# A change to a kernel

A Trainium2 kernel in raw Bass. Each change is traced through the code before it is run; then its result is given, and at the end why.

## The inputs

From the reference program:

~~~python
kernel_name = 'mk_flamingo_gated_d1_seqx_r4_84b567'
~~~

The reference program's inputs, by name, type and shape:

~~~text
x: float32 [32, 256, 256]
ctx_1024: float32 [32, 77, 256]
mask_BxS2_ik0: int32 [32, 77]
g_xattn: float32 [1]
g_ffn: float32 [1]
L0_xattn_Wq: float32 [256, 256]
L0_xattn_bq: float32 [256]
L0_xattn_Wk: float32 [256, 256]
L0_xattn_bk: float32 [256]
L0_xattn_Wv: float32 [256, 256]
L0_xattn_bv: float32 [256]
L0_xattn_Wfc: float32 [256, 256]
L0_xattn_bfc: float32 [256]
L0_ffn_gate_kernel: float32 [256, 8]
L0_ffn_w0_kernel: float32 [8, 256, 512]
L0_ffn_w1_kernel: float32 [8, 256, 512]
L0_ffn_wo_kernel: float32 [8, 512, 256]
~~~

## The kernel

This version passes the check below. Parts that the changes do not touch are left out, as marked.

~~~python
from contextlib import ExitStack
import concourse.bass as bass
from concourse import mybir
F32 = mybir.dt.float32
BF16 = mybir.dt.bfloat16
F32R = mybir.dt.float32r
I32 = mybir.dt.int32
U32 = mybir.dt.uint32
ALU = mybir.AluOpType
ACT = mybir.ActivationFunctionType
AX_X = mybir.AxisListType.X
P = 128
EPS = 1e-5
MASKED = -1e10
TOP_K = 2
ROW = 2
def flamingo_gated_layer(nc, x, ctx_in, mask, g_xattn, g_ffn, Wq, bq, Wk, bk, Wv, bv, Wfc, bfc,
                         gate_kernel, w0, w1, wo, out):
    B, S, D = x.shape
    K2 = ctx_in.shape[1]
    HD = 16
    H = D // HD
    QT = S // P
    NT = B * QT
    DC = D // P
    E, _, F = w0.shape
# ... lines 27 to 39 stand in the diff
    VW = HD + 1
    T_GROUPS = [(0, 4), (4, 8), (8, CH)]
    REGION = NT + 1
    MOE_T = NT * TOP_K + E - 1
    SPARE = MOE_T - NT * TOP_K
# ... lines 45 to 55 left out
    with ExitStack() as ctx, ExitStack() as attention:
        memory = ctx
        def sb(name, shape, dt=F32):
            return memory.enter_context(nc.sbuf_tensor(name, shape, dt))
# ... lines 60 to 77 left out
        wT = {n: sb(f"{n}T", [P, DC, D]) for n in ("wk", "wq", "wv", "wfc")}
        gate_sb = sb("gate_sb", [P, DC, E])
        bias = sb("bias", [P, 3, DC])
# ... lines 81 to 83 left out
        upper = sb("upper", [P, P], BF16)
        ones = sb("ones", [P, P], BF16)
# ... lines 86 to 90 left out
        own = sb("own", [P, HC])
# ... lines 92 to 105 left out
        xb = sb("xb", [P, 2, QT, D])
        xg = sb("xg", [P, 2, QT, D])
        cb = sb("cb", [K2, 2, D])
        xn = sb("xn", [P, QT, D])
        xnT = sb("xnT", [P, DC, S])
        ctxT = sb("ctxT", [P, DC, K2])
        vparts = sb("vparts", [K2, 3, D], BF16)
        vrest = sb("vrest", [K2, D])
# ... lines 114 to 120 stand in the diff
        prob = sb("prob", [P, 2, CH * P])
        probT = sb("probT", [P, CH, P])
        mx = sb("mx", [P, 2, H])
        neg_mx = sb("neg_mx", [P, 2, H - S_FULL * HB])
        rden = sb("rden", [P, H])
# ... lines 126 to 128 left out
        st1 = sb("st1", [P, QT, 6])
        mv1 = sb("mv1", [P, QT, 2])
# ... lines 131 to 141 left out
        xn2T = sb("xn2T", [P, DC, P])
        logit = sb("logit", [P, E])
# ... lines 144 to 147 left out
        chosen_any = sb("chosen_any", [P, E], BF16)
# ... lines 149 to 152 left out
        pos = sb("pos", [P, E])
        base = sb("base", [P, E])
# ... lines 155 to 165 left out
        tile_i = sb("tile_i", [P, MOE_T], I32)
        tile_f = sb("tile_f", [P, MOE_T])
        past = sb("past", [P, MOE_T, E])
        texp = sb("texp", [P, MOE_T])
        texp2 = sb("texp2", [P, MOE_T])
        tblk = sb("tblk", [P, MOE_T])
        raw = sb("raw", [P, 4, DC, D])
        mask_sb = prob[:].rearrange("p t n -> p (t n)").bitcast(I32)[:, 0:B * K2]
        attention.close()
# ... lines 175 to 185 stand in the diff
        x1_out, pad_out, scattered = [sem("x1_out0"), sem("x1_out1")], sem("pad_out"), [sem(f"scattered{j}") for j in range(4)]
        iota_done, ident_done, dv_const = sem("iota_done"), sem("ident_done"), sem("dv_const")
        wT_ps, wT_sb, tanh_done, valid_done = sem("wT_ps"), sem("wT_sb"), sem("tanh_done"), sem("valid_done")
        stat1, mvar1, eps1, rstd1, xn_done = sem("stat1"), sem("mvar1"), sem("eps1"), sem("rstd1"), sem("xn_done")
        xg_done, kbd_done, mrow_done = sem("xg_done"), sem("kbd_done"), sem("mrow_done")
        ctxT_ps, ctxT_sb, xT_ps, xT_sb = sem("ctxT_ps"), sem("ctxT_sb"), sem("xT_ps"), sem("xT_sb")
        k_ps, k_sb, q_ps, q_sb, v_ps, v_sb = (sem(n) for n in ("k_ps", "k_sb", "q_ps", "q_sb", "v_ps", "v_sb"))
        q_lo, k_raw, k_hi = sem("q_lo"), sem("k_raw"), sem("k_hi")
# ... lines 194 to 196 left out
        s_ps, s_max, s_sub, p_done = sem("s_ps"), sem("s_max"), sem("s_sub"), sem("p_done")
        s_neg, s_heads = sem("s_neg"), sem("s_heads")
        t_ps, t_sb, o_ps, o_rec, o_sb = sem("t_ps"), sem("t_sb"), sem("o_ps"), sem("o_rec"), sem("o_sb")
        oT_ps, oT_sb, y_ps, x1_done = sem("oT_ps"), sem("oT_sb"), sem("y_ps"), sem("x1_done")
        stat2, mvar2, eps2, rstd2, xn2_done = sem("stat2"), sem("mvar2"), sem("eps2"), sem("rstd2"), sem("xn2_done")
        n2T_ps, n2T_sb, g_ps, r_ps = sem("n2T_ps"), sem("n2T_sb"), sem("g_ps"), sem("r_ps")
        l_cp, l_max, l_idx, l_idf, l_oh, l_any, gap_done = (
            sem(n) for n in ("l_cp", "l_max", "l_idx", "l_idf", "l_oh", "l_any", "gap_done"))
        egap_done, w_sum, w_rec, w_one, w_done = (sem(n) for n in ("egap_done", "w_sum", "w_rec", "w_one", "w_done"))
        pos_done, base_done, pick_done, slotf_done, slot_done = (
            sem(n) for n in ("pos_done", "base_done", "pick_done", "slotf_done", "slot_done"))
        row_copy, row_id = sem("row_copy"), sem("row_id")
        passed = {e.engine: sem(f"passed{n}") for n, e in enumerate((nc.sync, nc.gpsimd, nc.vector))}
        tab, tab_done = sem("tab"), sem("tab_done")
# ... lines 211 to 217 stand in the diff
        PEELED = 2
        def batches(eng, body):
            for b in range(PEELED * UNR):
# ... lines 221 to 226 left out
        def tiles(eng, body, n=MOE_T, unroll=4):
# ... lines 228 to 236 left out
        def known(v, least):
            return not isinstance(v, int) or v >= least
        def below(v, end):
            return not isinstance(v, int) or v < end
        def after(eng, *waits):
            for done, v in waits:
                eng.wait_ge(done, v)
            if waits:
                eng.sem_inc(passed[eng.engine], 1)
# ... lines 246 to 252 left out
        def _(sp):
            def load_batch(b, u):
                sp.dma_start(xb[:, u], x_t[b] if isinstance(b, int) else x_t[bass.ds(b, 1)].rearrange("o p t d -> p (o t) d")).then_inc(x_in[u], 16)
                sp.dma_start(cb[:, u], ctx_in[b] if isinstance(b, int) else ctx_in[bass.ds(b, 1)].rearrange("o k d -> k (o d)")).then_inc(ctx_in_s[u], 16)
            sp.dma_start(xb[:, 0], x_t[0]).then_inc(x_in[0], 16)
            sp.dma_start(cb[:, 0], ctx_in[0]).then_inc(ctx_in_s[0], 16)
            for n, w in enumerate((Wk, Wq, Wv, Wfc)):
# ... lines 260 to 265 stand in the diff
            for s in range(SPARE):
                t0 = (E * REGION + s) * P
                sp.dma_start(routed[t0:t0 + P, :], pad_rows[:]).then_inc(pad_out, 16)
            def load_piece(q):
                for n, w in enumerate((w0, w1)):
                    rows_ = w.rearrange("e k f -> (e k) f")
                    sp.dma_start(w_raw[:, n], rows_[bass.ds(q * P, P), :]).then_inc(raw_w, 16)
                rows_ = wo.rearrange("e k d -> (e k) d")
                src = rows_[bass.ds(q * 2 * P, 2 * P), :].rearrange("(o p) d -> p o d", o=2)
                sp.dma_start(w_raw[:, 2].rearrange("p (o d) -> p o d", o=2), src).then_inc(raw_w, 16)
            def store_piece(q):
                sp.wait_ge(w_lo, FR * (q + 1))
                dst = split_w[q] if isinstance(q, int) else split_w[bass.ds(q, 1)].rearrange("o p n -> p (o n)")
                sp.dma_start(dst, w_part[:].rearrange("p s r f -> p (s r f)").bitcast(F32)).then_inc(split_out, 16)
            def fetch_part(q, part):
                if q or part:
                    sp.wait_ge(w_in, 16 * (2 * q + part))
                sp.dma_start(w_all[:, q, part].rearrange("p r f -> p (r f)").bitcast(F32), split_w[q][:, part * QW:(part + 1) * QW]).then_inc(w_in, 16)
            load_piece(0)
            def store_x1(i, slot_):
                sp.wait_ge(x1_done, i + 1)
                dst = out[i * P:(i + 1) * P, :] if isinstance(i, int) else out[bass.ds(i * P, P), :]
                sp.dma_start(dst, x1[:, slot_]).then_inc(x1_out[slot_], 16)
            def batch(b, u, n):
# ... lines 290 to 300 left out
                if early:
                    sp.wait_ge(split_out, 16 * (LOOPS - 1))
# ... lines 303 to 312 left out
            sp.wait_ge(pad_out, 16 * (1 + E + SPARE))
            for done in x1_out:
                sp.wait_ge(done, 16 * B)
            for done in (*scattered, tab_done):
                sp.wait_ge(done, 32 * NT // 4 if done is not tab_done else 1)
            for done in et_in:
                sp.wait_ge(done, 16)
            sp.wait_ge(split_out, 16 * NQ)
# ... lines 321 to 324 left out
        def _(gp):
# ... lines 326 to 329 left out
            gp.iota(head_i[:], [[P, CH], [-K2, H]], base=0, channel_multiplier=1).then_inc(iota_done, 1)
            gp.iota(own_i[:], [[-HD, HC]], base=0, channel_multiplier=1).then_inc(iota_done, 1)
            gp.iota(token_i[:], [[P, NT]], base=0, channel_multiplier=1).then_inc(iota_done, 1)
            gp.iota(expert_i[:], [[0, 2], [1, E]], base=0, channel_multiplier=0).then_inc(iota_done, 1)
            gp.iota(tile_i[:], [[1, MOE_T]], base=0, channel_multiplier=0).then_inc(iota_done, 1)
            gp.iota(pad_i[:], [[0, 1]], base=NT * P, channel_multiplier=1).then_inc(iota_done, 1)
            gp.memset(upper[:], 1.0).then_inc(iota_done, 1)
            gp.wait_ge(iota_done, N_IOTA)
            gp.affine_select(out=upper[:], in_=upper[:], compare_op=ALU.is_gt, fill=0.0, base=0,
                             pattern=[[1, P]], channel_multiplier=-1).then_inc(ident_done, 1)
            def rstd_1(b):
                after(gp, (mvar1, QT * (b + 1)))
                gp.tensor_scalar(ve1[:], mv1[:, :, 1], EPS, 1.0, ALU.add, ALU.mult).then_inc(eps1, 1)
                gp.tensor_scalar(neg1[:], mv1[:, :, 0], 0.0, -1.0, ALU.add, ALU.mult).then_inc(eps1, 1)
                if known(b, 1):
                    gp.wait_ge(xn_done, QT * b)
                gp.wait_ge(eps1, 2 * (b + 1))
                gp.tensor_tensor(rs1[:], ve1[:], half_neg[:], ALU.pow).then_inc(neg1_done, 1)
# ... lines 348 to 359 stand in the diff
                    gp.wait_ge(x1_done, QT * (b - 1))
                for t in range(QT):
                    gp.tensor_tensor(xg[:, u, t], xb[:, u, t], bfc_rows[:], ALU.add).then_inc(xg_done, 1)
# ... lines 363 to 368 left out
            def rstd_2(i):
                after(gp, (mvar2, i + 1))
                gp.tensor_scalar(ve2[:], mv2[:, 1:2], EPS, 1.0, ALU.add, ALU.mult).then_inc(eps2, 1)
                gp.tensor_scalar(neg2[:], mv2[:, 0:1], 0.0, -1.0, ALU.add, ALU.mult).then_inc(eps2, 1)
# ... lines 373 to 377 left out
                gp.tensor_tensor(shift2[:], neg2[:], rs2[:], ALU.mult).then_inc(rstd2, 1)
            def number_rows(i, u4):
                after(gp, (xn2_done, i + 1))
                gp.tensor_copy(rows[:, u4, :, D], token_id[:, bass.ds(i, 1)].to_broadcast([P, TOP_K])).then_inc(row_id, 1)
            def weigh(i, u4):
                after(gp, (egap_done, i + 1))
                gp.tensor_scalar(wsum[:], egap[:], 1.0, 1.0, ALU.add, ALU.mult).then_inc(w_sum, 1)
# ... lines 385 to 387 left out
                gp.tensor_tensor(rows[:, u4, 0, D + 1:D + 2], wrec[:], tanhg[:, 1:2], ALU.mult).then_inc(w_one, 1)
                gp.wait_ge(w_one, i + 1)
                gp.tensor_tensor(rows[:, u4, 1, D + 1:D + 2], rows[:, u4, 0, D + 1:D + 2], egap[:], ALU.mult).then_inc(w_done, 1)
# ... lines 391 to 398 left out
            def batch(b, u, n):
                more, more2 = below(b, B - 1), below(b, B - 2)
# ... lines 401 to 432 left out
            def load_rows(t, u):
                if known(t, 2):
                    after(gp, (etT_ps, t - 1), (eid_done, 2 * (t - 1)))
                r = gp.value_load(tblk_i[0:1, bass.ds(t, 1)], min_val=0, max_val=E * REGION + SPARE - 1)
                gp.dma_start(et[:, u % 2], routed[bass.ds(r * P, P), :]).then_inc(et_in[u % 2], 16)
            def add_rows(t, u):
                after(gp, (ey_done, t + 1), (eid_done, 2 * (t + 1)), *([(added, 16 * t)] if known(t, 1) else []))
                gp.indirect_dma_start(out=out, out_offset=bass.IndirectOffsetOnAxis(ap=eid[:, u:u + 1], axis=0),
                                      in_=ey[:, u % 2, :], in_offset=None, compute_op=ALU.add).then_inc(added, 16)
# ... lines 442 to 444 left out
            gp.wait_ge(pad_out, 16 * (1 + E + SPARE))
            for done in scattered:
                gp.wait_ge(done, 32 * NT // 4)
# ... lines 448 to 457 stand in the diff
            gp.wait_ge(added, 16 * MOE_T)
        @block.scalar
        def _(act):
            act.dma_start(mask_sb, mask.rearrange("b k -> (b k)").rearrange("(o n) -> o n", o=1).to_broadcast([P, B * K2])).then_inc(mask_in, 16)
            act.dma_start(gates[:, 0:1], gx.to_broadcast([P, 1])).then_inc(gates_in, 16)
# ... lines 463 to 476 stand in the diff
                if known(b, 1):
                    act.wait_ge(v_nat, b)
                act.copy(ctxT[:].rearrange("p c k -> p (c k)"), psK[:, 0:DC * K2]).then_inc(ctxT_sb, 1)
            def norm_1(b, u):
# ... lines 481 to 483 left out
                for t in range(QT):
                    act.activation(xn[:, t], xb[:, u, t], ACT.Identity, bias=shift1[:, t:t + 1], scale=rs1[:, t:t + 1]).then_inc(xn_done, 1)
            def x_evac(b):
                act.wait_ge(xT_ps, b + 1)
                act.copy(xnT[:].rearrange("p c s -> p (c s)"), psA[:]).then_inc(xT_sb, 1)
            def q_evac(b, u):
                act.wait_ge(q_ps, b + 1)
                for a in range(DC):
                    act.activation(qT[:, u, 0, a], psA[:, a * S:(a + 1) * S], ACT.Identity, bias=bias[:, 0, a:a + 1]).then_inc(q_sb, 1)
            def t_evac(i, g):
# ... lines 494 to 497 left out
                act.copy(probT[:, c0:c1].rearrange("p c q -> p (c q)"), psT[:, 0:(c1 - c0) * P]).then_inc(t_sb, 1)
            def exp_scores(i, t):
                act.wait_ge(s_neg, i + 1)
                for j, h in enumerate(range(S_FULL * HB, H)):
                    act.activation(prob[:, t, h * K2:(h + 1) * K2], psS[:, S_FULL, j * K2:(j + 1) * K2], ACT.Exp,
                                   bias=neg_mx[:, t, j:j + 1], scale=scale).then_inc(s_heads, 1)
                act.wait_ge(s_sub, i + 1)
                shifted = prob[:, t, 0:S_FULL * HB * K2]
                act.activation(shifted, shifted, ACT.Exp, scale=scale).then_inc(p_done, 1)
            def norm_2(i, t, u4, n):
                act.wait_ge(rstd2, i + 1)
                if known(n, 1):
                    act.wait_ge(scattered[u4], 32 * n)
                act.activation(rows[:, u4, 0, 0:D], x1[:, t], ACT.Identity, bias=shift2[:], scale=rs2[:]).then_inc(xn2_done, 1)
# ... lines 512 to 522 stand in the diff
                    act.wait_ge(w_done, i)
                act.activation(egap[:], gap[:], ACT.Exp).then_inc(egap_done, 1)
            def o_evac(i):
                act.wait_ge(oT_ps, i + 1)
                for c in range(DC):
                    act.activation(onT[:, c], psY[:, c * P:(c + 1) * P], ACT.Identity, bias=bias[:, 2, c:c + 1]).then_inc(oT_sb, 1)
            def split_high(q, r):
# ... lines 530 to 532 left out
                act.copy(w_part[:, 0, r], w_raw[:, r]).then_inc(w_hi, 1)
            def copy_row(i, u4):
                act.wait_ge(xn2_done, i + 1)
                act.copy(rows[:, u4, 1, 0:D], rows[:, u4, 0, 0:D]).then_inc(row_copy, 1)
            def v_first(b):
                act.wait_ge(v_nat, b + 1)
                act.copy(vparts[:, 0], psA[0:K2, 0:D]).then_inc(v_part, 1)
# ... lines 540 to 549 left out
            def batch(b, u, n):
                more, more2 = below(b, B - 1), below(b, B - 2)
                for t in range(QT):
# ... lines 553 to 562 left out
                    if t == 1 and more2:
# ... lines 564 to 566 left out
                    if known(i, 2):
                        n2_evac(i - 2)
                    if t == 0 or more:
# ... lines 570 to 576 stand in the diff
                        x_evac(b + 2)
                    if t == 0 and more:
                        v_first(b + 1)
                    if t == 0 or more:
                        t_evac(i + 1, 0)
                    if t == 0 and more2:
                        ctx_evac(b + 2)
            batches(act, batch)
            o_evac(NT - 1)
            exp_gap(NT - 3)
# ... lines 587 to 598 stand in the diff
                act.wait_ge(etT_ps, t + 1)
                act.copy(etT[:, u % 2, 0].rearrange("p c q -> p (c q)"), psG[:, 0:D]).then_inc(etT_hi, 1)
            def silu(t, u):
# ... lines 602 to 604 left out
                act.activation(hs[:], banks4[:, u % 2], ACT.Silu).then_inc(hs_done, 1)
            def g_evac(t):
# ... lines 607 to 609 left out
                act.copy(hgT[:, 0].rearrange("p c q -> p (c q)"), psT[:]).then_inc(hgT_hi, 1)
            def y_evac(t, u):
# ... lines 612 to 614 left out
                act.activation(ey[:, u % 2], psB[:, 0:D], ACT.Copy, scale=ewt[:, u:u + 1]).then_inc(ey_done, 1)
# ... lines 616 to 625 left out
            g_evac(MOE_T - 1)
            y_evac(MOE_T - 1, (MOE_T - 1) % 4)
        @block.vector
        def _(dve):
            dve.memset(half_neg[:], -0.5).then_inc(half_done, 1)
            dve.memset(pad_rows[:, 0:D], 0.0).then_inc(dv_const, 1)
# ... lines 632 to 638 stand in the diff
                if known(b, 1):
                    dve.wait_ge(rstd1, b)
                for t in range(QT):
                    dve.bn_stats(st1[:, t], xb[:, u, t]).then_inc(stat1, 1)
                after(dve, (stat1, QT * (b + 1)))
                for t in range(QT):
# ... lines 645 to 648 left out
            dve.tensor_copy(pad_rows[:, D:D + 1], pad_i[:]).then_inc(valid_done, 1)
            dve.tensor_copy(token_id[:], token_i[:]).then_inc(valid_done, 1)
            dve.tensor_copy(expert_f[:], expert_i[:]).then_inc(valid_done, 1)
            dve.tensor_copy(tile_f[:], tile_i[:]).then_inc(valid_done, 1)
            dve.tensor_copy(head_f[:], head_i[:]).then_inc(valid_done, 1)
            dve.tensor_copy(own_f[:], own_i[:]).then_inc(valid_done, 1)
            dve.wait_ge(valid_done, 11)
            dve.tensor_scalar(head_lt[:], head_f[:], K2 - 0.5, None, ALU.is_lt).then_inc(valid_done, 1)
            dve.tensor_scalar(own_lt[:], own_f[:], HD - 0.5, None, ALU.is_lt).then_inc(valid_done, 1)
            dve.tensor_scalar(region0[:], expert_f[:, 0], float(REGION * P), None, ALU.mult).then_inc(valid_done, 1)
            dve.tensor_scalar(base[:], expert_f[:, 0], float(REGION * P), None, ALU.mult).then_inc(valid_done, 1)
            dve.wait_ge(valid_done, 15)
# ... lines 661 to 669 stand in the diff
            dve.tensor_scalar(valid[:], mask_sb, 0, None, ALU.not_equal).then_inc(valid_done, 1)
            dve.tensor_scalar(masked[:], mask_sb, 0, MASKED / scale, ALU.is_equal, ALU.mult).then_inc(valid_done, 1)
# ... lines 672 to 682 stand in the diff
            def q_low(b, u):
                dve.wait_ge(q_sb, DC * (b + 1))
                for a in range(DC):
                    biased_low(qT[:, u, 1, a], psA[:, a * S:(a + 1) * S], bias[:, 0, a:a + 1], qT[:, u, 0, a]).then_inc(q_lo, 1)
# ... lines 687 to 693 stand in the diff
            def k_split(b, part):
                dve.wait_ge(k_raw, DC * (b + 1))
                if part == 0:
                    dve.tensor_copy(kT2[:, 0], kT[:]).then_inc(k_hi, 1)
                else:
                    dve.wait_ge(k_hi, b + 1)
                    dve.tensor_tensor(kT2[:, 1], kT[:], kT2[:, 0].bitcast(F32), ALU.subtract).then_inc(k_sb, 1)
            def v_split(b, part):
                if part == 0:
                    dve.wait_ge(v_part, 3 * b + 1)
                    dve.tensor_tensor(vrest[:], psA[0:K2, 0:D], vparts[:, 0], ALU.subtract).then_inc(v_rest, 1)
# ... lines 705 to 710 left out
            def v_evac(b, u):
                dve.wait_ge(v_ps, b + 1)
                dve.tensor_tensor(vbd[:, u, :, :, 0:HD].rearrange("p c h d -> p (c h) d"),
                                  psA[:, 0:CH * 3 * HD].rearrange("p (n d) -> p n d", d=HD),
                                  head_of[:].rearrange("p c (h o) -> p (c h) o", o=1).to_broadcast([P, CH * 3, HD]), ALU.mult).then_inc(v_sb, 1)
            split = S_FULL * HB
# ... lines 717 to 729 stand in the diff
                                  ALU.subtract).then_inc(s_sub, 1)
            def o_norm(i):
                dve.wait_ge(o_ps, i + 1)
                ov = psB[:, 0:H * VW].rearrange("p (h d) -> p h d", d=VW)
                dve.reciprocal(rden[:], ov[:, :, HD]).then_inc(o_rec, 1)
                dve.wait_ge(o_rec, i + 1)
                dve.tensor_tensor(on[:].rearrange("p (h d) -> p h d", d=HD), ov[:, :, 0:HD],
                                  rden[:].rearrange("p (h o) -> p h o", o=1).to_broadcast([P, H, HD]), ALU.mult).then_inc(o_sb, 1)
            def residual_1(i, u, t, b):
                dve.wait_ge(y_ps, i + 1)
                dve.wait_ge(xg_done, QT * (b + 1))
# ... lines 741 to 744 left out
                dve.scalar_tensor_tensor(out=x1[:, t], in0=psY, scalar=tanhg[:, 0:1], in1=xg[:, u, t], op0=ALU.mult, op1=ALU.add).then_inc(x1_done, 1)
                dve.wait_ge(x1_done, i + 1)
# ... lines 747 to 752 stand in the diff
                after(dve, (l_max, i + 1))
                dve.max_index(topi[:], top[:], logit[:]).then_inc(l_idx, 1)
# ... lines 755 to 757 left out
                dve.wait_ge(l_idx, i + 1)
                dve.tensor_copy(topf[:], topi[:, 0:TOP_K]).then_inc(l_idf, 1)
                dve.wait_ge(l_idf, i + 1)
                dve.tensor_tensor(chosen[:], expert_f[:], topf[:].rearrange("p (k o) -> p k o", o=1).to_broadcast([P, TOP_K, E]), ALU.is_equal).then_inc(l_oh, 1)
                dve.wait_ge(l_oh, i + 1)
                dve.tensor_tensor(chosen_any[:], chosen[:, 0], chosen[:, 1], ALU.add).then_inc(l_any, 1)
# ... lines 764 to 773 stand in the diff
                dve.tensor_reduce(slotf[:], picked[:], AX_X, ALU.add).then_inc(slotf_done, 1)
                dve.wait_ge(slotf_done, i + 1)
                dve.tensor_copy(slot[:, u4], slotf[:]).then_inc(slot_done, 1)
                dve.wait_ge(base_done, i + 1)
            k_evac(0)
            k_split(0, 0)
            k_split(0, 1)
            q_low(0, 0)
# ... lines 782 to 790 stand in the diff
            k_split(1, 1)
            def batch(b, u, n):
                more, more2 = below(b, B - 1), below(b, B - 2)
                for t in range(QT):
                    i = b * QT + t
                    u4 = u * QT + t
                    keys = t == 0 and known(b, 1) and more
                    softmax = t == 0 or more
                    placed = known(i, 3)
                    if keys:
                        k_evac(b + 1)
# ... lines 802 to 822 stand in the diff
                        s_shift(i + 1, 1 - t)
                    if t == 0 and more:
                        q_low(b + 1, 1 - u)
                    if t == 0 and more2:
                        stats_1(b + 2, u, n + 1)
# ... lines 828 to 836 stand in the diff
            batches(dve, batch)
            free_rows(NT - 3, 0)
# ... lines 839 to 848 stand in the diff
            place(NT - 1, 3)
            steps = [0]
# ... lines 851 to 854 left out
            step(dve.tensor_copy(base_i[:], base[:]))
            step(dve.tensor_tensor(cnt_f[:], base[:], region0[:], ALU.subtract))
            step(dve.tensor_scalar(cnt_f[:], cnt_f[:], float(P - 1), None, ALU.add))
# ... lines 858 to 872 left out
            def glu(t, u):
                dve.wait_ge(h1_ps, t + 1)
                dve.wait_ge(hs_done, t + 1)
                dve.tensor_tensor(hs[:], banks4[:, 2 + u % 2], hs[:], ALU.mult).then_inc(hg_done, 1)
# ... lines 877 to 898 left out
        def _(pe):
# ... lines 900 to 906 left out
            PARTS = ((0, 0), (0, 1), (1, 0))
            def ctx_T(b, u, n):
                pe.wait_ge(ctx_in_s[u], 16 * (n + 1))
                if known(b, 1):
                    pe.wait_ge(k_raw, DC * b)
# ... lines 912 to 914 left out
            def keys(b):
                pe.wait_ge(ctxT_sb, b + 1)
# ... lines 917 to 920 left out
            def x_T(b):
                pe.wait_ge(xn_done, QT * (b + 1))
# ... lines 923 to 934 left out
            def values(b):
                pe.wait_ge(q_lo, DC * (b + 1))
                for c in range(DC):
                    m = pe.matmul(psA[0:K2, 0:D], ctxT[:, c], wT["wv"][:, c], start=(c == 0), stop=(c == DC - 1))
                m.then_inc(v_nat, 1)
            def flatten_values(b):
                pe.wait_ge(v_part, 3 * (b + 1))
                for j in range(CH):
                    s = P * j % K2
                    h = first_head[j]
                    for n in range(3):
                        m = pe.matmul(psA[:, j * 3 * HD:(j + 1) * 3 * HD], pick_key[:, s:s + P], vparts[:, n, h * HD:(h + 3) * HD], start=(n == 0), stop=(n == 2))
# ... lines 947 to 966 stand in the diff
                    pe.wait_ge(p_done, i + 1)
                if known(3 * i + g, 1):
# ... lines 969 to 972 left out
            def attend(i, u, b, g):
                pe.wait_ge(t_sb, 3 * i + g + 1)
                if g == 0:
                    pe.wait_ge(v_sb, b + 1)
                    if known(i, 1):
                        pe.wait_ge(o_sb, i)
                for c in range(*T_GROUPS[g]):
                    h = first_head[c]
                    m = pe.matmul(psB[:, h * VW:(h + 3) * VW], probT[:, c], vbd[:, u, c].rearrange("p h d -> p (h d)"),
                                  start=(c == 0), stop=(c == CH - 1), skip_group_check=True)
                if g == 2:
                    m.then_inc(o_ps, 1)
            def o_T(i):
                pe.wait_ge(o_sb, i + 1)
                if known(i, 1):
                    pe.wait_ge(x1_done, i)
                for c in range(DC):
                    m = pe.transpose(psY[:, c * P:(c + 1) * P], on[:, c * P:(c + 1) * P], ident[:])
# ... lines 991 to 1015 stand in the diff
            keys(0)
            queries(0, 0)
            queries(0, 1)
            values(0)
# ... lines 1020 to 1024 left out
            keys(1)
# ... lines 1026 to 1028 left out
            def batch(b, u, n):
                more, more2 = below(b, B - 1), below(b, B - 2)
                for t in range(QT):
                    i = b * QT + t
                    u4 = u * QT + t
# ... lines 1034 to 1085 stand in the diff
            def e_T(t, u, h):
                pe.wait_ge(et_in[u % 2], 16 * (h + 1))
                if known(t, 1):
                    pe.wait_ge(etT_lo, t)
                for c in range(DC):
                    m = pe.transpose(psG[:, c * P:(c + 1) * P], et[:, u % 2, c * P:(c + 1) * P], ident[:])
                m.then_inc(etT_ps, 1)
            w_of = w_all[:].rearrange("p (e c) s r f -> p e (c s r f)", c=DC)
            def weight(e, c, part, run, first=0, n=F):
# ... lines 1095 to 1157 left out
def kernel(**inputs):
# ... lines 1159 to 1168 left out
    B, S, D = inputs["x"].shape
# ... lines 1170 to 1173 left out
~~~

## The check

Each version is built for the chip and then run in the instruction-level simulator with its race detector on. The run must end, and the outputs must be finite and agree with the reference within bounds. A version can fail by a data race, a semaphore race, a deadlock, NaN or inf, wrong values, a read of memory that it has not written, or a refusal by the build. The simulator fills memory that was never written with NaN and refuses most reads of bytes that still belong to an earlier tile. The race detector takes semaphore waits and drains, with what follows from them, as order. Queue order serves between TensorE's matmuls and transposes, except in the row-tile case below; on another engine it does not order a compute instruction's write after an earlier compute instruction's read, whatever the distance. It also counts as data races, when nothing orders them, two engines on one PSUM bank and 32-partition quadrant, reads included; two matmuls from different row tiles of one tiling mode into one bank and quadrant; and two Pool instructions in which different Q7 cores both read or both write the same 16 partitions, the cores being counted from each operand's start partition. A wait on an engine's compute instruction covers its earlier compute instructions. Most reads of SBUF or PSUM bytes last written under another tensor's name are refused, padding included.

## Change 1, to the kernel above

~~~diff
--- before.py
+++ after.py
@@ -27,13 +27,15 @@
     FC = F // P
     scale = float(HD) ** -0.5
     assert QT == 2 and DC == 2 and B % 4 == 0
-    HB = 512 // K2
     HC = P // HD
-    S_BANKS = [(n, h, min(HB, H - h)) for n, h in enumerate(range(0, H, HB))]
-    S_PIECES = [(n, c, max(h, c * HC), min(h + k, (c + 1) * HC)) for n, h, k in S_BANKS for c in range(DC)
-                if max(h, c * HC) < min(h + k, (c + 1) * HC)]
-    S_FULL = H // HB
-    assert len(S_BANKS) == 3 and S_FULL == 2
+    ROWS = 32
+    HP = ROWS // HD
+    RG = P // ROWS
+    HB = HP * DC
+    S_BANKS = [(n, h, HB) for n, h in enumerate(range(0, H, HB))]
+    S_FULL = RG - 1
+    PAIR = HP * K2
+    assert len(S_BANKS) == RG == 4 and HB * K2 <= 512
     HK = H * K2
     CH = -(-HK // P)
     first_head = [min(P * c // K2, H - 3) for c in range(CH)]
@@ -114,7 +116,8 @@
         qT = sb("qT", [P, 2, 2, DC, S], F32R)
         kT = sb("kT", [P, DC, K2])
         kT2 = sb("kT2", [P, 2, DC, K2], F32R)
-        kbd = sb("kbd", [P, 2, 2, DC, HC, K2], F32R)
+        kbd = sb("kbd", [P, 2, 2, DC, HP, K2], F32R)
+        own2 = sb("own2", [P, HP])
         share = sb("share", [P, P], BF16)
         mrow = sb("mrow", [P, 2, K2], BF16)
         vbd = sb("vbd", [P, 2, CH, 3, VW])
@@ -175,11 +178,14 @@
         memory = ctx
         w_all = sb("w_all", [P, NQ, 2, FR, F], F32R)
         banks4 = ps("banks4", [P, 4, 512])
-        psS, psK, psY = banks4[:, 0:3], banks4[:, 3], banks4[:, 3, D:2 * D]
+        psS = banks4
         psT = ps("psT", [P, 512])
         psG = ps("psG", [P, 512])
         psA = ps("psA", [P, 512])
         psB = ps("psB", [P, 512])
+        psK, psL, psR = psB[:, H * VW:H * VW + DC * K2], psB[:, 440:440 + E], psB[:, 448:448 + 2 * E]
+        psY = psG[:, D:2 * D]
+        assert H * VW + DC * K2 <= 440 and E == 8
         raw_in, const_in, mask_in, gates_in = sem("raw_in"), sem("const_in"), sem("mask_in"), sem("gates_in")
         raw_w, w_lo, w_hi, split_out, w_in = sem("raw_w"), sem("w_lo"), sem("w_hi"), sem("split_out"), sem("w_in")
         gate_in, x_in, ctx_in_s = sem("gate_in"), [sem("x_in0"), sem("x_in1")], [sem("ctx_in0"), sem("ctx_in1")]
@@ -211,7 +217,7 @@
         et_in, etT_ps, etT_hi, etT_lo, h0_ps, h1_ps = [sem("et_in0"), sem("et_in1")], sem("etT_ps"), sem("etT_hi"), sem("etT_lo"), sem("h0_ps"), sem("h1_ps")
         hs_done, hg_done, hgT_ps, hgT_hi, hgT_lo, ey_ps, ey_done, eid_done, added = (
             sem(n) for n in ("hs_done", "hg_done", "hgT_ps", "hgT_hi", "hgT_lo", "ey_ps", "ey_done", "eid_done", "added"))
-        CONST_LOADS = 1 + 3 * 2
+        CONST_LOADS = 1 + 2 * DC * RG + DC
         N_IOTA = 8
         UNR = 2
         LOOPS = B // UNR
@@ -260,6 +266,12 @@
                 sp.dma_start(raw[:, n], w.rearrange("(c p) d -> p c d", p=P)).then_inc(raw_in, 16)
             load_batch(1, 1)
             sp.dma_start(gate_sb[:], gate_kernel.rearrange("(c p) e -> p c e", p=P)).then_inc(gate_in, 16)
+            with nc.allow_non_contiguous_dma(reason="biases, one word a partition"):
+                for n, v in enumerate((bk, bq)):
+                    for c in range(DC):
+                        for j in range(RG):
+                            h = (j * DC + c) * ROWS
+                            sp.dma_start(bias[j * ROWS:(j + 1) * ROWS, 1 - n, c:c + 1], v[h:h + ROWS].rearrange("(q o) -> q o", o=1)).then_inc(const_in, 16)
             sp.wait_ge(dv_const, 1)
             sp.dma_start(out[NT * P:NT * P + P, :], pad_rows[:, 0:D]).then_inc(pad_out, 16)
             sp.wait_ge(dv_const, 2)
@@ -348,12 +360,12 @@
                 gp.wait_ge(neg1_done, b + 1)
                 gp.tensor_tensor(shift1[:], neg1[:], rs1[:], ALU.mult).then_inc(rstd1, 1)
             def spread_keys(b, u):
-                after(gp, *([(s_ps, QT * (b - 1))] if known(b, 2) else []))
+                after(gp, *([(s_ps, RG * QT * (b - 1))] if known(b, 2) else []))
                 gp.tensor_copy(mrow[:, u], masked[:, bass.ds(b * K2, K2)]).then_inc(mrow_done, 1)
                 gp.wait_ge(k_sb, b + 1)
-                for a, c in ((a, c) for a in range(2) for c in range(DC)):
-                    gp.tensor_tensor(kbd[:, u, a, c], kT2[:, a, c].bitcast(F32).rearrange("p (o k) -> p o k", o=1).to_broadcast([P, HC, K2]),
-                                     own[:].rearrange("p (h o) -> p h o", o=1).to_broadcast([P, HC, K2]), ALU.mult).then_inc(kbd_done, 1)
+                for a in range(2):
+                    gp.tensor_tensor(kbd[:, u, a], kT2[:, a].bitcast(F32).rearrange("p c (o k) -> p c o k", o=1).to_broadcast([P, DC, HP, K2]),
+                                     own2[:].rearrange("p (o s l) -> p o s l", o=1, l=1).to_broadcast([P, DC, HP, K2]), ALU.mult).then_inc(kbd_done, 1)
             def residual(b, u, n):
                 gp.wait_ge(x_in[u], 16 * (n + 1))
                 if known(b, 2):
@@ -448,10 +460,10 @@
             load_rows(0, 0)
             load_rows(1, 1)
             def tile(t, u, q):
+                if below(t, MOE_T - 2):
+                    load_rows(t + 2, u + 2)
                 if known(t, 2):
                     add_rows(t - 2, (u - 2) % 4)
-                if below(t, MOE_T - 2):
-                    load_rows(t + 2, u + 2)
             tiles(gp, tile)
             for t in range(MOE_T - 2, MOE_T):
                 add_rows(t, t % 4)
@@ -463,14 +475,19 @@
             act.dma_start(gates[:, 1:2], gf.to_broadcast([P, 1])).then_inc(gates_in, 16)
             act.dma_start(bfc_rows[:], bfc.rearrange("(o d) -> o d", o=1).to_broadcast([P, D])).then_inc(const_in, 16)
             with nc.allow_non_contiguous_dma(reason="biases, one word a partition"):
-                for n, v in enumerate((bq, bk, bv)):
-                    for a in range(DC):
-                        act.dma_start(bias[:, n, a:a + 1], v[a * P:(a + 1) * P].rearrange("(q o) -> q o", o=1)).then_inc(const_in, 16)
+                for a in range(DC):
+                    act.dma_start(bias[:, 2, a:a + 1], bv[a * P:(a + 1) * P].rearrange("(q o) -> q o", o=1)).then_inc(const_in, 16)
             act.wait_ge(gates_in, 32)
             act.activation(tanhg[:], gates[:], ACT.Tanh).then_inc(tanh_done, 1)
             for n, name in enumerate(wT):
                 act.wait_ge(wT_ps, n + 1)
-                act.copy(wT[name][:].rearrange("p c d -> p (c d)"), banks4[:, n]).then_inc(wT_sb, 1)
+                if name in ("wk", "wq"):
+                    for c in range(DC):
+                        m = act.copy(wT[name][:, c].rearrange("p (c j q) -> p j c q", c=DC, j=RG),
+                                     banks4[:, n, c * D:(c + 1) * D].rearrange("p (j c q) -> p j c q", c=DC, j=RG))
+                    m.then_inc(wT_sb, 1)
+                else:
+                    act.copy(wT[name][:].rearrange("p c d -> p (c d)"), banks4[:, n]).then_inc(wT_sb, 1)
             act.wait_ge(const_in, 16 * CONST_LOADS)
             def ctx_evac(b):
                 act.wait_ge(ctxT_ps, b + 1)
@@ -512,11 +529,6 @@
             def n2_evac(i):
                 act.wait_ge(n2T_ps, i + 1)
                 act.copy(xn2T[:].rearrange("p c q -> p (c q)"), psG[:, 0:D]).then_inc(n2T_sb, 1)
-            def l_evac(i):
-                act.wait_ge(g_ps, i + 1)
-                if known(i, 1):
-                    act.wait_ge(l_idx, i)
-                act.copy(logit[:], psG[:, D:D + E]).then_inc(l_cp, 1)
             def exp_gap(i):
                 act.wait_ge(gap_done, i + 1)
                 if known(i, 1):
@@ -570,7 +582,6 @@
                         exp_scores(i + 1, 1 - t)
                     if known(i, 2):
                         copy_row(i - 2, (u4 - 2) % 4)
-                        l_evac(i - 2)
                     if u4 >= 4 - FR:
                         split_high(n, u4 - (4 - FR))
                     if t == 1 and more2:
@@ -587,12 +598,10 @@
             norm_2(NT - 2, 0, 2, LOOPS - 1)
             n2_evac(NT - 2)
             copy_row(NT - 2, 2)
-            l_evac(NT - 2)
             exp_gap(NT - 2)
             norm_2(NT - 1, 1, 3, LOOPS - 1)
             n2_evac(NT - 1)
             copy_row(NT - 1, 3)
-            l_evac(NT - 1)
             exp_gap(NT - 1)
             pad_experts(act, range(1, E, 2))
             def e_evac(t, u):
@@ -632,7 +641,7 @@
             dve.memset(pad_rows[:, D + 1:D + 2], 0.0).then_inc(valid_done, 1)
             dve.memset(neg_one[:], -1.0).then_inc(valid_done, 1)
             dve.memset(ones[:], 1.0).then_inc(valid_done, 1)
-            dve.memset(share[:], 1.0 / P).then_inc(valid_done, 1)
+            dve.memset(share[:], 1.0 / ROWS).then_inc(valid_done, 1)
             dve.memset(one_e[:], 1.0).then_inc(valid_done, 1)
             def stats_1(b, u, n):
                 dve.wait_ge(x_in[u], 16 * (n + 1))
@@ -661,9 +670,10 @@
             dve.scalar_tensor_tensor(out=own[:], in0=own_f[:], scalar=-0.5, in1=own_lt[:], op0=ALU.is_gt, op1=ALU.mult).then_inc(valid_done, 1)
             dve.scalar_tensor_tensor(out=head_f[:], in0=head_f[:], scalar=-0.5, in1=head_lt[:], op0=ALU.is_gt, op1=ALU.mult).then_inc(valid_done, 1)
             dve.wait_ge(valid_done, 17)
+            dve.tensor_reduce(own2[:], own[:].rearrange("p (j s) -> p s j", s=HP), AX_X, ALU.add).then_inc(valid_done, 1)
             for c in range(CH):
                 dve.tensor_copy(head_of[:, c], head_f[:, c, first_head[c]:first_head[c] + 3]).then_inc(valid_done, 1)
-            dve.wait_ge(valid_done, 17 + CH)
+            dve.wait_ge(valid_done, 18 + CH)
             for u in range(2):
                 dve.tensor_copy(vbd[:, u, :, :, HD], head_of[:]).then_inc(valid_done, 1)
             dve.wait_ge(mask_in, 16)
@@ -672,11 +682,11 @@
             dve.wait_ge(const_in, 16 * CONST_LOADS)
             dve.wait_ge(tanh_done, 1)
             dve.tensor_scalar(bfc_rows[:], bfc_rows[:], tanhg[:, 0:1], None, ALU.mult).then_inc(valid_done, 1)
-            dve.wait_ge(valid_done, 22 + CH)
+            dve.wait_ge(valid_done, 23 + CH)
             dve.memset(prob[:, :, HK:CH * P], 0.0).then_inc(valid_done, 1)
             dve.wait_ge(ident_done, 2)
             dve.tensor_copy(pick_key[:].rearrange("p (o k) -> p o k", o=3), ident[0:K2, 0:K2].rearrange("p (o k) -> p o k", o=1).to_broadcast([K2, 3, K2])).then_inc(valid_done, 1)
-            dve.wait_ge(valid_done, 24 + CH)
+            dve.wait_ge(valid_done, 25 + CH)
             dve.engine_nop().then_inc(dv_const, 1)
             def biased_low(dst, ps_part, bias_part, high):
                 return dve.scalar_tensor_tensor(out=dst, in0=ps_part, scalar=bias_part, in1=high.bitcast(F32), op0=ALU.add, op1=ALU.subtract)
@@ -687,7 +697,7 @@
             def k_evac(b):
                 dve.wait_ge(k_ps, b + 1)
                 if known(b, 1):
-                    dve.wait_ge(kbd_done, 2 * DC * b)
+                    dve.wait_ge(kbd_done, 2 * b)
                 for a in range(DC):
                     dve.scalar_tensor_tensor(out=kT[:, a], in0=psK[:, a * K2:(a + 1) * K2], scalar=bias[:, 1, a:a + 1],
                                              in1=valid[:, bass.ds(b * K2, K2)], op0=ALU.add, op1=ALU.mult).then_inc(k_raw, 1)
@@ -717,13 +727,14 @@
             S_PARTS = [(psS[:, 0:S_FULL, 0:HB * K2].rearrange("p n (h k) -> p n h k", k=K2), 0, S_FULL, HB),
                        (psS[:, S_FULL:S_FULL + 1, 0:(H - split) * K2].rearrange("p n (h k) -> p n h k", k=K2), split, 1, H - split)]
             def s_largest(i, t, part):
-                dve.wait_ge(s_ps, i + 1)
+                dve.wait_ge(s_ps, RG * (i + 1))
                 sv, h0, n, k = S_PARTS[part]
                 dve.tensor_reduce(mx[:, t, h0:h0 + n * k].rearrange("p (n h) -> p n h", n=n), sv, AX_X, ALU.max).then_inc(s_max, 1)
             def s_negate(i, t):
-                dve.wait_ge(s_max, 2 * (i + 1))
+                dve.wait_ge(s_max, 2 * i + 1)
                 dve.tensor_scalar(neg_mx[:, t], mx[:, t, S_FULL * HB:H], -scale, None, ALU.mult).then_inc(s_neg, 1)
             def s_shift(i, t):
+                dve.wait_ge(s_max, 2 * (i + 1))
                 sv, h0, n, k = S_PARTS[0]
                 dve.tensor_tensor(prob[:, t, h0 * K2:(h0 + n * k) * K2].rearrange("p (n h k) -> p n h k", n=n, k=K2), sv,
                                   mx[:, t, h0:h0 + n * k].rearrange("p (n h o) -> p n h o", n=n, o=1).to_broadcast([P, n, k, K2]),
@@ -747,6 +758,11 @@
                 dve.bn_stats(st2[:], x1[:, t]).then_inc(stat2, 1)
                 after(dve, (stat2, i + 1), *([(rstd2, i)] if known(i, 1) else []))
                 dve.bn_aggr(mv2[:], st2[:]).then_inc(mvar2, 1)
+            def logits(i):
+                dve.wait_ge(g_ps, i + 1)
+                if known(i, 1):
+                    dve.wait_ge(l_idx, i)
+                dve.tensor_copy(logit[:], psL).then_inc(l_cp, 1)
             def choose(i):
                 after(dve, (l_cp, i + 1))
                 dve.max(top[:], logit[:]).then_inc(l_max, 1)
@@ -764,10 +780,10 @@
             def free_rows(i, part):
                 if part == 0:
                     dve.wait_ge(r_ps, i + 1)
-                    dve.tensor_tensor(pos[:], psG[:, D + E:D + 2 * E], base[:], ALU.add).then_inc(pos_done, 1)
+                    dve.tensor_tensor(pos[:], psR[:, 0:E], base[:], ALU.add).then_inc(pos_done, 1)
                 else:
                     dve.wait_ge(pos_done, i + 1)
-                    dve.tensor_tensor(base[:], psG[:, D + 2 * E:D + 3 * E], base[:], ALU.add).then_inc(base_done, 1)
+                    dve.tensor_tensor(base[:], psR[:, E:2 * E], base[:], ALU.add).then_inc(base_done, 1)
             def place(i, u4):
                 dve.tensor_tensor(picked[:], chosen[:], pos[:].rearrange("p (o e) -> p o e", o=1).to_broadcast([P, TOP_K, E]), ALU.mult).then_inc(pick_done, 1)
                 dve.wait_ge(pick_done, i + 1)
@@ -782,9 +798,9 @@
             for part in range(3):
                 v_split(0, part)
             v_evac(0, 0)
-            for part in range(2):
-                s_largest(0, 0, part)
+            s_largest(0, 0, 1)
             s_negate(0, 0)
+            s_largest(0, 0, 0)
             s_shift(0, 0)
             k_evac(1)
             k_split(1, 0)
@@ -802,21 +818,16 @@
                     if t == 1 and more:
                         v_split(b + 1, 0)
                     if softmax:
-                        s_largest(i + 1, 1 - t, 0)
+                        s_largest(i + 1, 1 - t, 1)
                     if keys:
                         k_split(b + 1, 0)
-                    if placed:
-                        free_rows(i - 3, 0)
-                    if softmax:
-                        s_largest(i + 1, 1 - t, 1)
-                    if keys:
-                        k_split(b + 1, 1)
-                    if placed:
-                        free_rows(i - 3, 1)
                     if t == 1 and more:
                         v_split(b + 1, 1)
                     if softmax:
                         s_negate(i + 1, 1 - t)
+                        s_largest(i + 1, 1 - t, 0)
+                    if keys:
+                        k_split(b + 1, 1)
                     if t == 1 and more:
                         v_split(b + 1, 2)
                     if softmax:
@@ -828,9 +839,14 @@
                     o_norm(i)
                     if t == 1 and more:
                         v_evac(b + 1, 1 - u)
+                    if placed:
+                        free_rows(i - 3, 0)
+                        free_rows(i - 3, 1)
+                    if known(i, 2):
+                        logits(i - 2)
                     if known(i, 1):
                         residual_1(i - 1, u if t else 1 - u, 1 - t, b if t else b - 1)
-                    if known(i, 3):
+                    if placed:
                         place(i - 3, (u4 - 3) % 4)
                     if known(i, 2):
                         choose(i - 2)
@@ -839,10 +855,12 @@
             free_rows(NT - 3, 1)
             residual_1(NT - 1, 1, 1, B - 1)
             place(NT - 3, 1)
+            logits(NT - 2)
             choose(NT - 2)
             free_rows(NT - 2, 0)
             free_rows(NT - 2, 1)
             place(NT - 2, 2)
+            logits(NT - 1)
             choose(NT - 1)
             free_rows(NT - 1, 0)
             free_rows(NT - 1, 1)
@@ -947,20 +965,24 @@
                 m.then_inc(v_ps, 1)
             def scores(i, u, t, b):
                 pe.wait_ge(q_lo, DC * (b + 1))
-                pe.wait_ge(kbd_done, 2 * DC * (b + 1))
+                pe.wait_ge(kbd_done, 2 * (b + 1))
                 pe.wait_ge(mrow_done, b + 1)
                 if known(i, 1):
                     pe.wait_ge(s_sub, i)
-                    pe.wait_ge(s_heads, (H - S_FULL * HB) * i)
-                for n, h, k in S_BANKS:
-                    pe.matmul(psS[:, n, 0:k * K2], share[:], mrow[:, u].rearrange("p (o k) -> p o k", o=1).to_broadcast([P, k, K2]),
+                    pe.wait_ge(s_heads, HB * i)
+                for j in range(RG):
+                    r0 = j * ROWS
+                    pe.matmul(psS[:, j, 0:HB * K2], share[r0:r0 + ROWS], mrow[r0:r0 + ROWS, u].rearrange("p (o k) -> p o k", o=1).to_broadcast([ROWS, HB, K2]),
                               start=True, stop=False, skip_group_check=True)
-                for (q_part, k_part), (n, c, h0, h1) in ((part, piece) for part in PARTS for piece in S_PIECES):
-                    first = S_BANKS[n][1]
-                    m = pe.matmul(psS[:, n, (h0 - first) * K2:(h1 - first) * K2], qT[:, u, q_part, c, t * P:(t + 1) * P],
-                                  kbd[:, u, k_part, c, h0 - c * HC:h1 - c * HC].rearrange("p h k -> p (h k)"),
-                                  start=False, stop=True, skip_group_check=True)
-                m.then_inc(s_ps, 1)
+                for q_part, k_part in PARTS:
+                    for c in range(DC):
+                        for j in range(RG):
+                            r0 = j * ROWS
+                            m = pe.matmul(psS[:, j, c * PAIR:(c + 1) * PAIR], qT[r0:r0 + ROWS, u, q_part, c, t * P:(t + 1) * P],
+                                          kbd[r0:r0 + ROWS, u, k_part, c].rearrange("p h k -> p (h k)"),
+                                          start=False, stop=True, skip_group_check=True)
+                            if (q_part, k_part) == PARTS[-1] and c == DC - 1:
+                                m.then_inc(s_ps, 1)
             def prob_T(i, t, g):
                 c0, c1 = T_GROUPS[g]
                 if g == 0:
@@ -991,25 +1013,29 @@
                 m.then_inc(oT_ps, 1)
             def project(i):
                 pe.wait_ge(oT_sb, DC * (i + 1))
+                if known(i, 1):
+                    pe.wait_ge(n2T_sb, i)
                 for c in range(DC):
                     m = pe.matmul(psY, onT[:, c], wT["wfc"][:, c], start=(c == 0), stop=(c == DC - 1))
                 m.then_inc(y_ps, 1)
             def n2_T(i, u4):
                 pe.wait_ge(xn2_done, i + 1)
-                if known(i, 1):
-                    pe.wait_ge(base_done, i)
+                if below(i, NT - 2):
+                    pe.wait_ge(oT_sb, DC * (i + 2))
+                else:
+                    pe.wait_ge(x1_done, NT)
                 for c in range(DC):
                     m = pe.transpose(psG[:, c * P:(c + 1) * P], rows[:, u4, 0, c * P:(c + 1) * P], ident[:])
                 m.then_inc(n2T_ps, 1)
             def gate(i):
                 pe.wait_ge(n2T_sb, i + 1)
                 for c in range(DC):
-                    m = pe.matmul(psG[:, D:D + E], xn2T[:, c], gate_sb[:, c], start=(c == 0), stop=(c == DC - 1))
+                    m = pe.matmul(psL, xn2T[:, c], gate_sb[:, c], start=(c == 0), stop=(c == DC - 1))
                 m.then_inc(g_ps, 1)
             def rank(i):
                 pe.wait_ge(l_any, i + 1)
-                pe.matmul(psG[:, D + E:D + 2 * E], upper[:], chosen_any[:], start=True, stop=True)
-                pe.matmul(psG[:, D + 2 * E:D + 3 * E], ones[:], chosen_any[:], start=True, stop=True).then_inc(r_ps, 1)
+                pe.matmul(psR[:, 0:E], upper[:], chosen_any[:], start=True, stop=True)
+                pe.matmul(psR[:, E:2 * E], ones[:], chosen_any[:], start=True, stop=True).then_inc(r_ps, 1)
             pe.wait_ge(wT_sb, 4)
             ctx_T(0, 0, 0)
             x_T(0)
@@ -1034,52 +1060,55 @@
                     prob_T(i, t, 1)
                     if t == 0 and more:
                         queries(b + 1, 0)
-                    if t == 0:
-                        if more:
-                            pe.wait_ge(k_raw, DC * (b + 2))
-                    elif more2:
-                        pe.wait_ge(ctxT_sb, b + 3)
                     if known(i, 1):
                         o_T(i - 1)
-                    if known(i, 3):
-                        rank(i - 3)
                     if t == 0 and more:
                         queries(b + 1, 1)
+                        pe.wait_ge(k_raw, DC * (b + 2))
+                    if t == 1 and more2:
+                        pe.wait_ge(ctxT_sb, b + 3)
                     attend(i, u, b, 0)
                     prob_T(i, t, 2)
                     attend(i, u, b, 1)
-                    attend(i, u, b, 2)
                     if known(i, 2):
                         n2_T(i - 2, (u4 - 2) % 4)
+                    attend(i, u, b, 2)
+                    if t == 0 and more:
+                        values(b + 1)
                     if t == 1 and more:
                         flatten_values(b + 1)
+                    if known(i, 2):
+                        pe.wait_ge(o_sb, i + 1)
+                        gate(i - 2)
+                    if known(i, 3):
+                        rank(i - 3)
                     if known(i, 1):
                         project(i - 1)
-                    if known(i, 2):
-                        gate(i - 2)
                     if t == 1 and more2:
                         x_T(b + 2)
-                    if t == 0 and more:
-                        values(b + 1)
                     if t == 0 or more:
                         prob_T(i + 1, 1 - t, 0)
                     if more:
                         scores(i + 2, 1 - u, t, b + 1)
                     if more2:
-                        if known(i, 1):
-                            pe.wait_ge(x1_done, i)
+                        pe.wait_ge(o_sb, i + 1)
+                        if known(i, 2):
+                            pe.wait_ge(l_cp, i - 1)
                         if t == 0:
                             ctx_T(b + 2, u, n + 1)
                         else:
                             keys(b + 2)
             batches(pe, batch)
             o_T(NT - 1)
+            pe.wait_ge(l_cp, NT - 2)
             rank(NT - 3)
             project(NT - 1)
             n2_T(NT - 2, 2)
+            pe.wait_ge(base_done, NT - 2)
             gate(NT - 2)
             rank(NT - 2)
             n2_T(NT - 1, 3)
+            pe.wait_ge(base_done, NT - 1)
             gate(NT - 1)
             rank(NT - 1)
             pe.wait_ge(tab_done, 1)
~~~

### Trace

1. Hunks in order.
 - Constants: heads are regrouped to RG=4 groups of 32 rows, HB=4, S_FULL=3, with one score bank per group.
 - SBUF: kbd shrinks; own2 is new.
 - PSUM: psS takes all of banks4; psK, psL and psR move into bank psB; psY moves to psG columns D:2D.
 - CONST_LOADS is recounted; SP loads bk and bq in permuted pieces.
 - Pool: spread_keys uses 2 products a batch; load_rows goes before add_rows.
 - ACT: wk and wq are evacuated with permuted columns; l_evac is removed.
 - DVE: share becomes 1/32, own2 is reduced, valid_done counts rise, s_largest runs part 1 first, and logits is new.
 - PE: scores uses row tiles, and project, n2_T, gate, rank, the batch order and the tail change.

2. Permutation. Destination column c*128+j*32+q takes source j*64+c*32+q, so row group j, chunk c holds heads 4j+2c and 4j+2c+1. The bias load uses `h = (j * DC + c) * ROWS`, the same map. Scores write bank j at `c * PAIR`, so bank j holds heads 4j to 4j+3 in order, as `prob[:, t, h * K2...]` expects. own2 sums own over j at fixed parity, which selects the head of a partition within its group. Values agree.

3. Counts. const_in: 1 + 16 + 2 = 19 loads equals CONST_LOADS. valid_done: own2 adds one, and 17+CH, 22+CH and 24+CH each rise by one. kbd_done: 2 a batch, and scores waits `2 * (b + 1)`. s_ps: 4 a tile; the kbd reuse wait is 4*2*(b-1), which covers tiles up to 2b-3. All match. Is own2 written before Pool reads it? DVE passes the valid_done wait before k_split increments k_sb, and Pool waits `k_sb, b + 1`.

4. Row tiles. Could two row tiles meet in one bank? `psS[:, j, ...]` pairs each r0=32j with its own bank, for the mask product and the key products alike. The share sum is 32 × 1/32 × mask = mask. Reuse waits on `s_sub, i` and `s_heads, HB * i`. Each row tile's last matmul increments s_ps and readers need all four, so no reliance on order across row tiles remains.

5. Softmax order. s_largest part 1 makes s_max 2i+1; s_negate waits that; ACT then reads bank 3 while DVE reads banks 0 to 2. Two engines share no bank here, and s_shift waits `2 * (i + 1)`.

6. Bank psB. The Trainium skill's PSUM page makes any two engines on one bank and quadrant collide, reads included. In the attention phase, writers are attend, gate, rank, ctx_T and keys; readers are DVE (o_norm, logits, free_rows, k_evac) and ACT (ctx_evac).
 - gate waits `o_sb, i + 1`. DVE then reaches free_rows(i-3), which waits r_ps, issued after gate; logits follows.
 - ctx_T and keys wait `o_sb, i + 1` and `l_cp, i - 1`, which covers free_rows too. ACT's ctx_evac finishes before attend through `ctxT_sb, b + 3`, and k_evac through `k_raw, DC * (b + 2)`.
 - With more2 false, does attend(i+1) follow logits(i-2)? o_T(i) comes first and waits `x1_done, i`, and residual_1(i-1) follows logits(i-2) on DVE. The question closes there.
 - Does a start=True break attend's accumulation? Between attend 0 and attend 2 only prob_T(2) (psT) and n2_T (psG) are issued, so no bits in psB are cleared.

7. Bank psG inside the loop. In iteration i, o_T(i-1) waits `x1_done, i - 1`; n2_T(i-2) waits `oT_sb, DC * i`; project(i-1) waits `oT_sb, DC * i` and `n2T_sb, i - 1`.
 - i=1: project(0), no n2T_sb wait.
 - i=2: n2_T(0) is issued, ACT n2_evac(0) makes n2T_sb 1, and project(1) waits 1. Satisfied.
 - A middle i: n2_evac(i-2) makes n2T_sb i-1, and project(i-1) waits i-1. Satisfied, since n2_T(i-2) precedes project(i-1) on PE.
 - Last, i=NT-1: n2_T(NT-3), n2T_sb reaches NT-2, and project(NT-2) waits NT-2. Satisfied.

8. Tail on PE: `o_T(NT - 1)`, `pe.wait_ge(l_cp, NT - 2)`, `rank(NT - 3)`, `project(NT - 1)`, `n2_T(NT - 2, 2)`. Here project precedes n2_T(NT-2), unlike the loop. What does project(NT-1) wait for? `if known(i, 1): pe.wait_ge(n2T_sb, i)` with i=NT-1 asks for n2T_sb ≥ NT-1.
 - n2T_sb is incremented once by each n2_evac; its count after the loop is NT-2, from evacuations 0 to NT-3.
 - The next is ACT's `n2_evac(NT - 2)` in its tail, which waits `n2T_ps, NT - 1`.
 - n2T_ps reaches NT-1 only from n2_T(NT-2), which stands behind project(NT-1) in the PE stream.
 PE therefore waits for an increment that only its own later instruction can enable.

9. Can anything else supply it? The whole batch loop body of PE is printed and issues n2_T only for i-2, so at most NT-3. n2_T(NT-2) also waits `x1_done, NT`, which needs residual_1(NT-1), which waits y_ps from project(NT-1); that only confirms that it cannot run earlier. The other waits in the PE tail are satisfiable: l_cp reaches NT-2 at logits(NT-3) in the last iteration, and rank(NT-3) has l_any from choose(NT-3).

10. Remaining places. DVE's removed l_evac wait on `l_idx, i` reappears in logits. Pool's load_rows(t+2) before add_rows(t-2) waits etT_ps and eid_done for tile t, which do not need add_rows(t-2) in the printed lines; the rest of the expert phase is left out. It is reached only after the PE tail anyway.

11. Weighing. Layout, counts, row tiles and the loop's bank orders hold on the printed lines. The tail does not: project(NT-1) requires n2T_sb = NT-1 while only NT-2 can be reached. This happens on every schedule, with DVE stuck in residual_1(NT-1) and ACT in the tail behind it. The forecast is a deadlock at the end of the attention phase.

Verdict before the run: it deadlocks (chance of passing: 3 in 100).

### Result

The version deadlocked.

~~~text
DeadlockException: Deadlock detected!
simulate(): machine quiescent with 15 timeline(s) still parked — deadlock:
  Core 0: PE waits for ACT, ACT waits for PE.
  The program has branches, so an instruction said to be still to come may never run.
  Core 0: PE is stuck at I-5670 (Matmult, kernel.py:1019): n2T_sb (Sem176) is 62 and must be >= 63. ACT I-2232 (TensorCopy, kernel.py:531) would add 1, but ACT is stuck at it; 1 more instruction would add to it.
  Core 0: ACT is stuck at I-2232 (TensorCopy, kernel.py:531): n2T_ps (Sem175) is 62 and must be >= 63. PE I-5675 (Matmult, kernel.py:1028) would add 1, but comes 4 instructions after I-5670, where PE is stuck; 1 more instruction would add to it.
  Core 0: SP is stuck at I-292 (DMACopy, kernel.py:300): x1_done (Sem169) is 63 and must be >= 64. DVE I-3563 (TensorScalarPtr, kernel.py:756) would add 1, but comes 2 instructions after I-3561, where DVE is stuck.
  Core 0: DVE is stuck at I-3561 (EventSemaphore, just before kernel.py:756): y_ps (Sem168) is 63 and must be >= 64. PE I-5671 (Matmult, kernel.py:1019) would add 1, but comes 1 instruction after I-5670, where PE is stuck.
  Core 0: PL is stuck at I-1156 (EventSemaphore, just before kernel.p
~~~

## Trying a fix

Step 8 found this fault. NT is 64: PE, at the Matmult of `project(NT - 1)`, sees n2T_sb 62 of 63; ACT, in `n2_evac(NT - 2)`, sees n2T_ps 62 of 63. Only NT-2 evacuations precede that product, so its wait must ask for NT-2.

~~~diff
--- before.py
+++ after.py
@@ -1015,5 +1015,5 @@
                 pe.wait_ge(oT_sb, DC * (i + 1))
                 if known(i, 1):
-                    pe.wait_ge(n2T_sb, i)
+                    pe.wait_ge(n2T_sb, i if below(i, NT - 1) else i - 1)
                 for c in range(DC):
                     m = pe.matmul(psY, onT[:, c], wT["wfc"][:, c], start=(c == 0), stop=(c == DC - 1))
~~~

The last project now needs n2T_sb 62, which is reached, so y_ps, x1_done and `n2_T(NT - 2, 2)` can follow. Bank psG stays safe: evacuation NT-3 is covered, oT_sb covers ACT's read of psY, and x1_done holds the next transposes. Psb's tail waits are met in order. What remains is risk in the expert phase, never reached so far: Pool's swapped `load_rows` and bank uses rest partly on left-out lines. Chance of passing: 85 in 100.

The patched version passed the check.

The run confirms that the lower wait ends the cycle and that the attention tail and expert phase then pass; it was not run on a chip. The patch cures the fault. Other calls keep their wait, and the last now asks for a count that `project(NT - 2)` already awaited. It gives up no part of the change. `n2_T(NT - 2, 2)` still starts after `x1_done, NT`.

## Why change 1 failed

The rule, from the code and message, is that a wait cannot be met by an increment that depends on a later instruction of the same stream. Before the change psY lay in `banks4[:, 3, D:2 * D]`, outside psG, and `project` had no n2T_sb wait, so its place before `n2_T(NT - 2, 2)` did no harm. A chip would hang too: the Trainium skill's page on debugging hangs lists unsatisfiable semaphore waits as a cause (not run).

The trace in hindsight. The forecast was right, and by the true cause. Step 8 decided it. Step 9 also saw the `x1_done, NT` wait of n2_T(NT-2), which rules out an earlier supplier; the patched version leaves that wait as it is, since project(NT-1) no longer needs that supplier.

Step 10 is false in "DVE's removed l_evac wait": the removed function was ACT's, `act.wait_ge(l_idx, i)`; the new DVE `logits` has its own wait. Step 10 also touches an expert phase whose lines are partly left out, and says so.

The failing run ends before that phase. The patched version keeps the new layout, row tiles, counts and loop order unchanged, which settles those doubts for the simulator's check only.

To carry over. When a new wait is put in a helper called both in a loop and in a hand-written tail, check that each call's supplier, followed through the other engines, depends on nothing that the waiting engine issues after the wait; where the tail runs in another order, the count must be the one that the tail's own order needs, or the order and the moved helper's waits must change.
